# A change to a kernel

A Trainium2 kernel in raw Bass. Each change is traced through the code before it is run; then its result is given, and at the end why.

## The inputs

From the reference program:

~~~python
kernel_name = 'mk_xattn_ffn_d4_seqx_r8_7108c0'
~~~

The reference program's inputs, by name, type and shape:

~~~text
x: float32 [4, 512, 128]
ctx_1024: float32 [4, 77, 128]
mask_BxS2_bk0: bool [4, 77]
L0_xattn_Wq: float32 [128, 1024]
L0_xattn_Wk: float32 [128, 1024]
L0_xattn_Wv: float32 [128, 1024]
L0_xattn_Wo: float32 [1024, 128]
L0_xattn_bo: float32 [128]
L0_ffn_norm_weight: float32 [128]
L0_ffn_gate_weight: bfloat16 [8, 128]
L0_ffn_gate_bias: bfloat16 [8]
L0_ffn_mlp1_weight: bfloat16 [8, 256, 128]
L0_ffn_mlp1_bias: bfloat16 [8, 256]
L0_ffn_mlp2_weight: bfloat16 [8, 128, 128]
L0_ffn_mlp2_bias: bfloat16 [8, 128]
L1_xattn_wq_w: float32 [128, 128]
L1_xattn_wq_b: float32 [128]
L1_xattn_wk_w: float32 [128, 128]
L1_xattn_wk_b: float32 [128]
L1_xattn_wv_w: float32 [128, 128]
L1_xattn_wv_b: float32 [128]
L1_xattn_dense_w: float32 [128, 128]
L1_xattn_dense_b: float32 [128]
L1_ffn_Wr: float32 [128, 8]
L1_ffn_W1: float32 [8, 128, 512]
L1_ffn_W2: float32 [8, 512, 128]
L2_xattn_W: float32 [128, 256]
L2_xattn_b: float32 [128]
L2_ffn_W1: float32 [8, 128, 512]
L2_ffn_b1: float32 [8, 512]
L2_ffn_W2: float32 [8, 512, 128]
L2_ffn_b2: float32 [8, 128]
L3_xattn_W: float32 [128, 128]
L3_xattn_b: float32 [128]
L3_ffn_gate_w: float32 [8, 128]
L3_ffn_w1: float32 [8, 128, 128]
L3_ffn_w2: float32 [8, 128, 128]
L3_ffn_w3: float32 [8, 128, 128]
L3_ffn_w1s: float32 [1, 128, 128]
L3_ffn_w2s: float32 [1, 128, 128]
L3_ffn_w3s: float32 [1, 128, 128]
~~~

## The kernel

This version passes the check below. Parts that the changes do not touch are left out, as marked.

~~~python
import numpy as np
import concourse.bass as bass
from concourse import mybir
from contextlib import ExitStack
F32 = mybir.dt.float32
BF16 = mybir.dt.bfloat16
U8 = mybir.dt.uint8
I32 = mybir.dt.int32
ALU = mybir.AluOpType
ACT = mybir.ActivationFunctionType
AXX = mybir.AxisListType.X
P = 128
B, SEQ, D = 4, 512, 128
G, J = B, SEQ // P
T = G * J
M = 77
H = 16
DH0, DH1 = 64, D // H
HM = H * M
NK = -(-HM // P)
CH = [min(P, HM - P * k) for k in range(NK)]
HEADS = [(0, 5), (5, 10), (10, 16)]
E = 8
F = 512
FC = F // P
CAP = T * P // E
# ... lines 27 to 34 stand in the diff
STAGES = ["a0", "f0", "a1", "f1", "a2", "f2", "a3", "f3"]
HEADED = ["a0", "a1"]
SIGNALS = {k: [(s, G) for s in STAGES] for k in ("st", "ln")}
SIGNALS |= {k: [(s, G) for s in STAGES if s != "f2"] for k in ("xt", "xte")}
SIGNALS |= {"ve": [(s, 1) for s in STAGES], "rstd": [(s, G) for s in STAGES]}
SIGNALS |= {"nv": [(s, 2) for s in STAGES]}
SIGNALS |= {k: [(s, 3 * T) for s in HEADED] + [("a3", G)] for k in ("sc", "sub", "pt")}
SIGNALS |= {"out": [(s, T) for s in HEADED] + [("a2", G), ("a3", G)]}
SIGNALS |= {k: [(s, T) for s in HEADED] for k in ("sm", "rs")}
SIGNALS |= {"p": [(s, T - 1) for s in HEADED], "last": [(s, 1) for s in HEADED]}
SIGNALS |= {"mx": [(s, 3 * T) for s in HEADED], "exp": [("a0", T), ("a1", T), ("a3", G)],
            "pte": [("a0", 4 * T), ("a1", 4 * T), ("a3", G)], "xb": [("a0", G), ("a1", G), ("a2", G)],
            "x": [("a0", T), ("f0", G), ("a1", T), ("a2", G), ("a3", T), ("f3", 2 * G)],
            "q": [("a1", G), ("a3", G)], "qe": [("a1", G), ("a3", G)],
            "lg": [("f0", 1), ("f1", 1), ("f3", 1)], "lge": [("f0", 1), ("f1", 1), ("f3", 1)],
            "gap": [("f0", 1), ("f1", 1), ("a3", G), ("f3", 1)], "gexp": [("f0", 1), ("f1", 1), ("f3", 1)],
            "cs": [("f0", 1), ("f3", 1)], "ct": [("f0", 2), ("f3", 2)], "cte": [("f0", 2), ("f3", 2)],
            "dn": [("f0", E * G), ("f1", E), ("f2", 2 * NBLK), ("f3", NU)],
            "up": [("f0", E * G), ("f1", 2 * E), ("f2", 2 * NBLK), ("f3", NU)],
# ... lines 54 to 61 stand in the diff
SIGNALS |= {f"xs{k}": [("f1", 16), ("f2", 16)] if k < T // 4 else [("f2", 16)] for k in range(-(-NBLK // 4))}
FROM_ONE = ["h", "out"]
HORD = [0, 2, 4, 6, 1, 3, 5, 7, 8, 10, 12, 14, 9, 11, 13, 15]
def later(n):
    return not isinstance(n, int) or n > 0
class Steps:
    def __init__(self, eng, sem, base=0):
        self.eng, self.sem, self.base, self.n = eng, sem, base, 0
    def __call__(self, ins):
        self.n += 1
        ins.then_inc(self.sem, 1)
        self.eng.wait_ge(self.sem, self.base + self.n)
def build(nc, A, out):
    ctx = ExitStack()
    with ctx:
        def sb(name, shape, dt=F32):
            return ctx.enter_context(nc.sbuf_tensor(name, shape, dt))
        sems = {}
        def sem(name):
            stage, _, signal = name.partition("_")
            if stage in STAGES and signal in SIGNALS:
                name = signal
            if name not in sems:
                sems[name] = ctx.enter_context(nc.semaphore(name))
            return sems[name]
        def at(name, n):
            stage, _, signal = name.partition("_")
            base = 1 if name in FROM_ONE or (stage in STAGES and signal in FROM_ONE) else 0
            for s, count in SIGNALS.get(signal, ()) if stage in STAGES else ():
                if s == stage:
                    return sem(name), n + base
                base += count
            assert stage not in STAGES or signal not in SIGNALS, name
            return sem(name), n + base
        def wait_for(eng, name, n):
# ... lines 97 to 103 stand in the diff
        queT = grpque[:, 1, :, :]
        xc = grpque[:, :, :, :].rearrange("p a j n -> p (a j n)").bitcast(BF16).rearrange("p (t d) -> p t d", t=T)
        nrm = xnT[:, 0:2, :].rearrange("p a n -> p (a n)").bitcast(BF16).rearrange("p (t d) -> p t d", t=T)
        nT = xnT[:, 2:4, :].rearrange("p a n -> p (a n)").bitcast(BF16).rearrange("p (g n) -> p g n", g=G)
        ident = sb("ident", [P, P])
        identb = sb("identb", [P, P], BF16)
        ctxr = sb("ctxr", [M, B, D])
        ctxT = sb("ctxT", [P, B * M])
        prb = sb("prb", [P, 4, HM])
        prT = sb("prT", [P, 2, NK * P])
        R1 = sb("R1", [P, B * HM + B * NK * P])
        R2 = sb("R2", [P, B * HM + B * NK * P])
        R3 = sb("R3", [P, 2 * E * F])
        keys0 = R1[:, 0:B * HM].rearrange("p (b n) -> p b n", b=B)
        vals0 = R1[:, B * HM:].rearrange("p (b k n) -> p b k n", b=B, k=NK)
        keys1 = R2[:, 0:B * HM].rearrange("p (b n) -> p b n", b=B)
        vals1 = R2[:, B * HM:].rearrange("p (b k n) -> p b k n", b=B, k=NK)
        w1_l1 = R3[:, 0:E * F].rearrange("p (e n) -> p e n", e=E)
        w2_l1 = R3[:, E * F:].rearrange("p (e c n) -> p e c n", e=E, c=FC)
        w1_l2 = R1[:, 0:E * F].rearrange("p (e n) -> p e n", e=E)
        w2_l2 = R1[:, B * HM:B * HM + E * F].rearrange("p (e c n) -> p e c n", e=E, c=FC)
        w13_l3 = R2[:, 0:9 * 256].rearrange("p (e n) -> p e n", e=9)
        w2_l3 = R2[:, 9 * 256:9 * 384].rearrange("p (e n) -> p e n", e=9)
        wq = R3[:, 0:1024]
        wk = R3[:, 1024:2048]
        wv = R3[:, 2048:3072]
        wo = R3[:, 3072:4096].rearrange("p (c n) -> p c n", c=8)
        wqT = R3[:, 4096:5120].rearrange("p (c n) -> p c n", c=8)
        w4r = R3[:, 7584:8096].rearrange("p (a n) -> p a n", a=4)
        kT = R3[:, 5120:5120 + 8 * B * M].rearrange("p (c n) -> p c n", c=8)
        vT = prT[:, :, :].rearrange("p a n -> p (a n)")[:, 0:8 * B * M].rearrange("p (c n) -> p c n", c=8)
        vstage = R2[0:M, 0:B * H * D].rearrange("p (b h n) -> p b h n", b=B, h=H)
        prbf = prb[:, :, :].rearrange("p a n -> p (a n)")
# ... lines 137 to 154 stand in the diff
        back = prbf[:, 0:T * D].rearrange("p (t n) -> p t n", t=T)
        p3 = prbf[:, 2048:2048 + G * J * M].rearrange("p (g j m) -> p g j m", g=G, j=J)
        que2 = grpque[:, :, :, :].rearrange("p a j n -> p a (j n)")
        w4T = sb("w4T", [P, 4, D])
        w3T = sb("w3T", [P, 3, D])
        gw3r = sb("gw3r", [E, D])
        gw3T = sb("gw3T", [P, E])
        wr1 = sb("wr1", [P, E])
        gw0r = sb("gw0r", [E, D], BF16)
        gw0T = sb("gw0T", [P, E], BF16)
        m1r = R1[:, B * HM + F:B * HM + F + 1024].bitcast(BF16).rearrange("p (e n) -> p e n", e=E)
        m1T = sb("m1T", [P, E * 2, P], BF16)
        m2r = R1[:, B * HM + F + 1024:B * HM + F + 1536].bitcast(BF16).rearrange("p (e n) -> p e n", e=E)
# ... lines 168 to 174 stand in the diff
        b1T = sb("b1T", [P, E * FC])
        nwB = sb("nwB", [P, D])
        gbB = sb("gbB", [P, E], BF16)
        boB = sb("boB", [P, 3, D])
        cols = sb("cols", [P, 4])
        rowc = sb("rowc", [P, B, D])
        ypT = sb("ypT", [P, B * M])
        maskw = sb("maskw", [P, M], I32)
# ... lines 183 to 186 left out
        iota = sb("iota", [P, E])
# ... lines 188 to 205 left out
        gs = sb("gs", [P, 12, T])
        gi = sb("gi", [P, T], I32)
        oh = sb("oh", [P, 2, T, E])
        ohb = sb("ohb", [P, 2, T, E], BF16)
        pre = sb("pre", [P, 2, E + T, E])
        blkc = sb("blkc", [P, NBLK, E])
        tot = sb("tot", [P, E])
        nblk = sb("nblk", [P, 3, E])
        cmp = sb("cmp", [P, E, T])
        thr = sb("thr", [P, T])
        kio = sb("kio", [P, 32])
# ... lines 217 to 239 stand in the diff
        J_VW = J_V1 + 1
        J_VB = J_VW + 16
        J_W3 = J_VB + 3 * B
        J_SM = J_W3 + 1
        J_M1 = J_SM + 1
        J_M2 = J_M1 + 2
        J_SMB = J_M2 + 1
# ... lines 247 to 250 left out
        def _(sp):
# ... lines 252 to 272 left out
            sp.dma_start(m1br[:, :], A["L0_ffn_mlp1_bias"]).then_inc(sem("ld_small"), 16)
            for a in range(3):
                sp.dma_start(m2row[a * E:(a + 1) * E, :], A["L0_ffn_mlp2_bias"]).then_inc(sem("ld_later"), 16)
            sp.dma_start(wr1[:, :], A["L1_ffn_Wr"]).then_inc(sem("ld_later"), 16)
            sp.dma_start(nwB[:, :], A["L0_ffn_norm_weight"].rearrange("(a n) -> a n", a=1).partition_broadcast(P)
                         ).then_inc(sem("ld_later"), 16)
            sp.dma_start(gbB[:, :], A["L0_ffn_gate_bias"].rearrange("(a n) -> a n", a=1).partition_broadcast(P)
# ... lines 280 to 292 stand in the diff
                             ).then_inc(sem("vw_out"), 16)
            sp.wait_ge(*at("vw_out", 16 * B))
            sp.wait_ge(*at("zeroed", 16 * NZERO))
            sp.wait_ge(*at("prep_mm", J_M2 + 1))
            for b in range(B):
                sp.dma_start(vals0[:, b, 0:NK - 1, :], vwd[b, 0:(NK - 1) * P, :].rearrange("(k p) n -> p k n", p=P)
                             ).then_inc(sem("vw_in"), 16)
                sp.dma_start(vals0[0:CH[-1], b, NK - 1, :], vwd[b, (NK - 1) * P:HM, :]).then_inc(sem("vw_in"), 16)
# ... lines 301 to 307 left out
            sp.dma_start(b2pair, A["L2_ffn_b2"].rearrange("(a e) d -> a e d", a=1).partition_broadcast(P)
                         ).then_inc(sem("ld_b2"), 16)
            for n, (w1, w3, w2) in enumerate([("w1", "w3", "w2"), ("w1s", "w3s", "w2s")]):
                e0, ne = (0, E) if n == 0 else (E, 1)
                sp.dma_start(w13_l3[:, e0:e0 + ne, 0:P], A["L3_ffn_" + w1].rearrange("e d n -> d e n")
                             ).then_inc(sem("ld_w_l3"), 16)
                sp.dma_start(w13_l3[:, e0:e0 + ne, P:2 * P], A["L3_ffn_" + w3].rearrange("e d n -> d e n")
# ... lines 315 to 335 stand in the diff
                    "p (b j) d -> p b j d", b=B)[:, g, :, :]).then_inc(sem("stored"), 16)
            sp.wait_ge(*at("stored", 16 * G))
        @block.gpsimd
        def _(pool):
            for name in FROM_ONE:
# ... lines 341 to 350 stand in the diff
            c(pool.affine_select(out=blk[:, :], in_=blk[:, :], compare_op=ALU.is_ge, fill=0.0,
                                 base=0, pattern=[[-DH1, H]], channel_multiplier=1))
            c(pool.affine_select(out=blk[:, :], in_=blk[:, :], compare_op=ALU.is_ge, fill=0.0,
                                 base=DH1 - 1, pattern=[[DH1, H]], channel_multiplier=-1))
            c(pool.memset(onesb[:, :], 1.0))
            c(pool.affine_select(out=lower[:, :], in_=onesb[:, :], compare_op=ALU.is_gt, fill=0.0,
                                 base=0, pattern=[[1, P]], channel_multiplier=-1))
            c(pool.iota(i32[:, :], pattern=[[1, 32]], base=0, channel_multiplier=0))
            c(pool.tensor_copy(kio[:, :], i32[:, :]))
            c(pool.tensor_scalar(iota[:, :], kio[:, 0:E], float(E), None, ALU.subtract))
            c(pool.tensor_scalar(thr[:, :], kio[:, 0:T], float(P), None, ALU.mult))
            c(pool.iota(i32[:, 0:T], pattern=[[P, T]], base=T * P, channel_multiplier=1))
            c(pool.tensor_copy(tok[:, :], i32[:, 0:T]))
            c(pool.memset(lowE[:, :, :], 1.0))
            c(pool.affine_select(out=lowE[:, :, :], in_=lowE[:, :, :], compare_op=ALU.is_gt, fill=0.0,
                                 base=0, pattern=[[1, E], [-1, E]], channel_multiplier=0))
            c(pool.memset(sel[:, :, :], 0.0))
            for a in range(3):
                c(pool.affine_select(out=sel[:, :, :], in_=sel[:, :, :], compare_op=ALU.not_equal, fill=1.0,
                                     base=-E * a, pattern=[[-1, E], [0, P]], channel_multiplier=1))
            c(pool.memset(pre[:, :, :, :], 0.0))
            def pow_rstd(name):
                pool.wait_ge(*at(name + "_ve", 1))
                for g in range(G):
                    pool.tensor_tensor(rstd[:, J * g:J * (g + 1)], ve[:, J * g:J * (g + 1)],
                                       nhalf[:, J * g:J * (g + 1)], ALU.pow).then_inc(sem(name + "_rstd"), 1)
            def attention(name, bias):
                def scale(g, j):
                    t = J * g + j
                    pool.wait_ge(*at(name + "_rs", t + 1))
                    pool.tensor_tensor(prb[:, j, :].rearrange("p (h m) -> p h m", h=H),
# ... lines 382 to 384 left out
                def group(g, first):
                    pool.wait_ge(*at(name + "_ln", G))
                    pool.tensor_tensor(X4(g), X4(g), boB[:, bias, :].unsqueeze(1).to_broadcast([P, J, D]),
# ... lines 388 to 392 left out
                with pool.Fori(1, G) as g:
# ... lines 394 to 400 left out
            assert c.n == NCONST
# ... lines 402 to 408 left out
            with pool.Fori(0, G) as g:
                for e in range(E):
                    n = E * g + e
                    pool.wait_ge(*at("f0_sg", n + 1))
                    pool.wait_ge(*at("f0_wl", n + 1))
                    pool.tensor_tensor(hid[:, e % 4, :], hid[:, e % 4, :], sig[:, e % 4, :],
                                       ALU.mult).then_inc(sem("f0_act"), 1)
            pow_rstd("a1")
            attention("a1", 1)
            def dispatch(name, rows):
# ... lines 419 to 432 stand in the diff
            pool.tensor_copy(b2first[:, :], b2pair[:, 0, :]).then_inc(sem("b2p"), 1)
            pool.wait_ge(*at("b2p", 1))
            for e in range(E):
# ... lines 436 to 442 stand in the diff
                pool.tensor_tensor(X4(g), X4(g), rowc[:, g, :].unsqueeze(1).to_broadcast([P, J, D]),
                                   ALU.add).then_inc(sem("a2_xb"), 1)
            pow_rstd("f2")
            dispatch("f2", rows2)
            one_bc = ones1[:, :].to_broadcast([P, F])
            def first2(k, a):
                e = pool.value_load(tabi[0:1, k, a:a + 1], min_val=0, max_val=E - 1)
                if later(k):
                    pool.wait_ge(*at("f2_up", 2 * k + a - 1))
# ... lines 452 to 463 stand in the diff
        def _(pe):
            job = [0]
            def begin(n):
                assert n == job[0]
                if n >= 8:
                    pe.wait_ge(*at("prep_ev", n - 7))
                return n % 8
            def end(ins):
                ins.then_inc(sem("prep_mm"), 1)
# ... lines 473 to 479 stand in the diff
                i = pe.transpose(bank[k][:, b * M:(b + 1) * M], ctxr[:, b, :], ident[0:M, 0:M])
            end(i)
            pe.wait_ge(*at("ld_wq", 16))
            for a in range(2):
                k = begin(J_WQ + a)
                for c in range(4):
                    i = pe.transpose(b4(k)[:, c, :], wq[:, (4 * a + c) * P:(4 * a + c + 1) * P], ident[:, :])
# ... lines 487 to 499 left out
            for a in range(4):
                i = pe.transpose(b4(k)[:, a, :], w4r[:, a, :], ident[:, :])
# ... lines 502 to 513 left out
            for b in range(B):
                for q in range(4):
                    k = begin(J_VW + 4 * b + q)
                    for a, h in enumerate(HORD[4 * q:4 * q + 4]):
                        o = DH0 * (h % 2)
                        i = mm(b4(k)[0:M, a, :], vT[o:o + DH0, h // 2, b * M:(b + 1) * M], wo[o:o + DH0, h // 2, :])
                    end(i)
            for b in range(B):
                pe.wait_ge(*at("vblk", b + 1))
                for q in range(3):
                    k = begin(J_VB + 3 * b + q)
                    for kk in range(4 * q, min(4 * q + 4, NK)):
                        i = mm(b4(k)[0:CH[kk], kk % 4, :], vblk[:, b % 2, kk * P:kk * P + CH[kk]], w4T[:, 3, :])
# ... lines 527 to 529 left out
            for a in range(3):
                i = pe.transpose(b4(k)[:, a, :], w3r[:, a, :], ident[:, :])
# ... lines 532 to 534 left out
            pe.transpose(bank[k][:, 0:E], gw3r[:, :], ident[0:E, 0:E])
            end(pe.transpose(bank[k][:, E:E + E * FC], b1r[:, :], ident[0:E * FC, 0:E * FC]))
# ... lines 537 to 555 left out
            for b in range(B):
                i = mm(b4(k)[:, b, :], csB[:, b, :], w3T[:, 1, :])
# ... lines 558 to 561 left out
            pe.wait_ge(*at("consts", NCONST))
            def turn(name):
                for g in range(G):
# ... lines 565 to 567 left out
                    for j in range(J):
                        i = pe.transpose(b4(6 + g % 2)[:, j, :], xn[:, J * g + j, :], ident[:, :])
                    i.then_inc(sem(name + "_xt"), 1)
            def attention(name, keys, vals, q_first):
# ... lines 572 to 579 left out
                def turned(g, j, first, last=False):
                    t = J * g + j
                    pe.wait_ge(*(at(name + "_last", 1) if last else at(name + "_p", t + 1)))
                    for q in range(3):
                        if not first:
                            pe.wait_ge(*at(name + "_pte", 4 * t - 3 + (q if q < 2 else 3)))
                        for k in range(4 * q, min(4 * q + 4, NK)):
                            i = pe.transpose(b4(3 + q)[0:CH[k], k % 4, :], prb[:, j, k * P:k * P + CH[k]], ident[:, :])
                        i.then_inc(sem(name + "_pt"), 1)
                def values(g, j, first):
# ... lines 590 to 594 left out
                    for k in range(NK):
                        if k in (0, 4, 8, 9):
                            pe.wait_ge(*at(name + "_pte", 4 * t + {0: 1, 4: 2, 8: 3, 9: 4}[k]))
                        i = mm(bank[6][:, 0:D], prT[0:CH[k], j % 2, k * P:(k + 1) * P],
# ... lines 599 to 616 left out
                with pe.Fori(1, G) as g:
# ... lines 618 to 655 left out
            def f0_down(g, e):
# ... lines 657 to 659 left out
                for j in range(J):
                    i = mm(b4(6)[:, j, :], hid[:, e % 4, j * P:(j + 1) * P], m2T[:, e, :], e == 0 and j == 0,
                           e == E - 1 and j == J - 1)
                i.then_inc(sem("f0_dn"), 1)
                if e == 0:
                    for j in range(J):
                        mm(b4(6)[:, j, :], CT.rearrange("p (t n) -> p t n", t=T)[:, J * g + j, :], m2row[:, :],
# ... lines 667 to 681 left out
            with pe.Fori(1, G) as g:
# ... lines 683 to 692 left out
                o = bank[4][:, 0:T * E]
                mm(o, lower[:, :], ohb[:, 0, :, :].rearrange("p t e -> p (t e)"), True, False)
                mm(o, onesb[:, :], ohb[:, 1, :, :].rearrange("p t e -> p (t e)"), False, True)
                mm(bank[3][:, 0:E], onesb[:, :], ohb[:, 0, T - 1, :], True, False)
                mm(bank[3][:, 0:E], onesb[:, :], ohb[:, 1, T - 1, :], False, True).then_inc(sem(name + "_rk"), 1)
            def turn_rows(name, srt, n):
                for g in range(0, n, 4):
                    pe.wait_ge(*at(f"{name}_xs{g // 4}", 16))
# ... lines 701 to 707 stand in the diff
                    pe.wait_ge(*at("f1_w1", 2 * i + a + 1))
                    for q in range(2):
                        if later(i):
                            pe.wait_ge(*at("f1_h", 4 * i + 2 * a + q - 3))
                        for c in range(2):
                            r = mm(bank[2 * a + q][:, c * CAP:(c + 1) * CAP],
                                   wsel1[:, a, (2 * q + c) * P:(2 * q + c + 1) * P],
                                   srtT[:, 0:T * P].rearrange("p (u n) -> p u n", n=CAP)[:, 2 * i + a, :])
                        r.then_inc(sem("f1_up"), 1)
                def down(i, a, last=False):
                    pe.wait_ge(*at("f1_w2", 2 * i + a + 1))
                    pe.wait_ge(*at("f1_h", 4 * i + 2 * a + 2))
                    if later(i):
                        pe.wait_ge(*at("f1_y", 2 * i + a - 1))
                    for r in range(2):
                        for c in range(FC):
                            x = mm(b4(4 + a)[:, r, :], hid1[:, a, c, r * P:(r + 1) * P], wsel2[:, a, c, :],
# ... lines 725 to 729 left out
                with pe.Fori(1, E // 2) as i:
# ... lines 731 to 735 left out
            def experts2():
                def up(k, a):
# ... lines 738 to 740 left out
                    for c in range(FC):
                        r = mm(b4(a)[:, c, :], wsel1[:, a, c * P:(c + 1) * P],
                               srtT[:, :].rearrange("p (k n) -> p k n", n=P)[:, k, :])
                    r.then_inc(sem("f2_up"), 1)
                def down(k, a):
                    pe.wait_ge(*at("f2_w2", 2 * k + a + 1))
                    pe.wait_ge(*at("f2_h", 2 * k + a + 1))
                    if later(k):
                        pe.wait_ge(*at("f2_y", 2 * k + a - 1))
                    for c in range(FC):
                        x = mm(bank[4 + a][:, 0:D], hid2[:, a, c, :], wsel2[:, a, c, :], c == 0, c == FC - 1)
# ... lines 752 to 755 left out
                with pe.Fori(1, NBLK) as k:
# ... lines 757 to 760 left out
                down(NBLK - 1, 1)
            turn("f1")
# ... lines 763 to 767 left out
            rank("f1")
            turn_rows("f1", srt1, T)
            pe.wait_ge(*at("f1_bte", 4))
            experts1()
            pe.wait_ge(*at("f1_y", E))
            turn("a2")
            for g in range(G):
                pe.wait_ge(*at("a2_xte", g + 1))
                for j in range(J):
                    i = mm(b4(g)[:, j, :], xnT[:, g, j * P:(j + 1) * P], w3T[:, 0, :])
                i.then_inc(sem("a2_out"), 1)
            pe.wait_ge(*at("a2_x", G))
            rank("f2")
            turn_rows("f2", srt2, NBLK)
            pe.wait_ge(*at("f2_bte", 6))
            experts2()
            pe.wait_ge(*at("f2_y", 2 * NBLK))
# ... lines 785 to 800 left out
            def a3_turned(g):
# ... lines 802 to 804 left out
                for j in range(J):
                    i = pe.transpose(b4(6 + g % 2)[0:M, j, :], p3[:, g, j, :], ident[:, :])
                i.then_inc(sem("a3_pt"), 1)
            def a3_values(g):
# ... lines 809 to 811 left out
                for j in range(J):
                    i = mm(b4(g % 2)[:, j, :], prT[0:M, g % 2, j * P:(j + 1) * P], ctxr[:, g, :])
# ... lines 814 to 841 left out
            def f3_down(n, s, e, g):
# ... lines 843 to 845 left out
                for j in range(J):
                    i = mm(b4(6)[:, j, :], hid[:, s, j * P:(j + 1) * P], w2_l3[:, e, :], e in (0, E) and j == 0,
# ... lines 848 to 873 left out
            with pe.Fori(1, G - 1) as g:
# ... lines 875 to 878 left out
        def _(act):
# ... lines 880 to 891 left out
            for a in range(2):
                k = ready(J_WQ + a)
                ev(wqT[:, 4 * a:4 * a + 4, :], b4(k))
# ... lines 895 to 901 left out
            ev(w4T[:, :, :], b4(k))
# ... lines 903 to 912 left out
            for b in range(B):
                for q in range(4):
                    k = ready(J_VW + 4 * b + q)
                    r = HORD[4 * q]
                    ev(vstage[:, b, r:r + 7:2, :], b4(k)[0:M, :, :])
            act.wait_ge(*at("vw_out", 16 * B))
            for b in range(B):
                for q in range(3):
                    k = ready(J_VB + 3 * b + q)
                    if q < 2:
                        ev(vals1[:, b, 4 * q:4 * q + 4, :], b4(k))
                    else:
                        ev(vals1[:, b, 8, :], b4(k)[:, 0, :], inc=False)
                        ev(vals1[0:CH[9], b, 9, :], b4(k)[0:CH[9], 1, :])
            k = ready(J_W3)
            ev(w3T[:, :, :], b4(k)[:, 0:3, :])
# ... lines 929 to 940 left out
            ev(rowc[:, :, :], b4(k), 1.0 / M)
# ... lines 942 to 952 left out
            def attention(name, q_first):
# ... lines 954 to 957 left out
                def evac(g, j, first):
# ... lines 959 to 961 left out
                    for q in range(3):
# ... lines 963 to 966 left out
                        else:
                            act.activation(prT[:, j % 2, 8 * P:9 * P], b4(5)[:, 0, :], ACT.Copy
                                           ).then_inc(sem(name + "_pte"), 1)
                            act.activation(prT[0:CH[9], j % 2, 9 * P:10 * P], b4(5)[0:CH[9], 1, :], ACT.Copy
# ... lines 971 to 988 left out
                with act.Fori(1, G) as g:
# ... lines 990 to 1004 left out
            act.activation(pad[:, :], ident[:, 0:1], ACT.Sigmoid)
# ... lines 1006 to 1012 left out
            def f0_unit(g, e):
# ... lines 1014 to 1024 left out
                act.activation(sig[:, e % 4, :], mlpg[:, s, :], ACT.Sigmoid, scale=ALPHA).then_inc(sem("f0_sg"), 1)
            for e in range(E):
                f0_unit(0, e)
            with act.Fori(1, G) as g:
                for e in range(E):
                    f0_unit(g, e)
            act.activation(pad[:, :], ident[:, 0:1], ACT.Exp)
# ... lines 1032 to 1041 left out
            turned("f1")
            gates_exp("f1")
            rows_turned("f1", T)
# ... lines 1045 to 1053 left out
            with act.Fori(1, E // 2) as i:
# ... lines 1055 to 1057 left out
            rows_turned("f2", NBLK)
            def relu2(k, a):
# ... lines 1060 to 1063 left out
                for c in range(FC):
                    i = act.activation(hid2[:, a, c, :], b4(a)[:, c, :], ACT.Relu,
# ... lines 1066 to 1070 left out
            with act.Fori(1, NBLK) as k:
# ... lines 1072 to 1104 left out
            with act.Fori(0, G) as g:
# ... lines 1106 to 1108 left out
        def _(dve):
# ... lines 1110 to 1117 left out
            def norm(name, dst=xn):
# ... lines 1119 to 1125 left out
                dve.tensor_scalar(nv[:, 4, :], nv[:, 2, :], 1.0 / D, LN_EPS, ALU.mult, ALU.add
# ... lines 1127 to 1132 left out
                elif name == "f2":
# ... lines 1134 to 1147 left out
            dve.wait_ge(*at("consts", NCONST))
# ... lines 1149 to 1170 left out
            dve.tensor_tensor(rowc[:, :, :], rowc[:, :, :], bc3(boB[:, 2, :], [P, B, D], 1), ALU.add
# ... lines 1172 to 1174 left out
            def attention(name, following):
# ... lines 1176 to 1190 left out
                def add(g, j):
# ... lines 1192 to 1195 left out
                    dve.tensor_tensor(X[:, t, :], bank[6][:, 0:D], X[:, t, :], ALU.add).then_inc(sem(name + "_x"), 1)
# ... lines 1197 to 1218 left out
                with dve.Fori(1, G) as g:
                    group(g, False)
                add(G - 1, 0)
                sums(G - 1, J - 1, False)
                dve.wait_ge(*at(name + "_rs", T))
                dve.tensor_tensor(prb[:, J - 1, :].rearrange("p (h m) -> p h m", h=H),
                                  prb[:, J - 1, :].rearrange("p (h m) -> p h m", h=H),
                                  bc3(rs[:, (J - 1) % 2, :], [P, H, M], 2), ALU.mult).then_inc(sem(name + "_last"), 1)
                for j in range(1, J):
                    add(G - 1, j)
# ... lines 1229 to 1236 stand in the diff
                c(dve.tensor_tensor(tA[:, :, :], src, bc3(gs[:, m, :], [P, T, E], 2), ALU.is_equal))
                c(dve.tensor_tensor(tA[:, :, :], tA[:, :, :], bc3(iota[:, :], [P, T, E], 1), ALU.mult))
                c(dve.tensor_reduce(gs[:, 11, :], tA[:, :, :], AXX, ALU.min))
                c(dve.tensor_tensor(dst, bc3(iota[:, :], [P, T, E], 1), bc3(gs[:, 11, :], [P, T, E], 2), ALU.is_equal))
            def top_two(c, src, m):
                top(c, src, oh[:, 0, :, :], m)
                c(dve.scalar_tensor_tensor(lg2[:, :, :], oh[:, 0, :, :], MASKED, src, ALU.mult, ALU.add))
# ... lines 1244 to 1246 left out
            for g in range(G):
                dve.wait_ge(*at("f0_sq", g + 1))
                dve.tensor_scalar(gs[:, 0, J * g:J * (g + 1)], gs[:, 4, J * g:J * (g + 1)], 1.0 / D, LN_EPS,
# ... lines 1250 to 1299 left out
            def f0_sum(g):
                dve.wait_ge(*at("f0_dn", E * (g + 1)))
                c = Steps(dve, sem("f0_fin"), g)
                dve.tensor_scalar(accb[:, :, :], b4(6), 1.0, None, ALU.mult).then_inc(sem("f0_ob"), 1)
                dve.wait_ge(*at("f0_ob", g + 1))
                c(dve.tensor_tensor(accb[:, :, :], accb[:, :, :], grp(xc[:, :, :], g), ALU.add))
                dve.tensor_tensor(grp(X[:, :, :], g), accb[:, :, :], grp(X[:, :, :], g), ALU.add
# ... lines 1307 to 1318 left out
            with dve.Fori(1, G) as g:
# ... lines 1320 to 1326 left out
            attention("a1", "f1")
# ... lines 1328 to 1345 left out
                dve.tensor_copy(ohb[:, 0, :, :], oh[:, 0, :, :])
                dve.tensor_tensor(ohb[:, 1, :, :], pre[:, 0, E:, :], oh[:, 0, :, :], ALU.subtract
                                  ).then_inc(sem(name + "_pre"), 1)
                dve.wait_ge(*at(name + "_rk", 1))
                dve.tensor_copy(tot[:, :], bank[3][:, 0:E])
                c(dve.tensor_copy(tA[:, :, :], bank[4][:, 0:T * E].rearrange("p (t e) -> p t e", t=T)))
            def chosen(c, m):
# ... lines 1353 to 1359 stand in the diff
                i.then_inc(sem(name + "_add"), 1)
                dve.wait_ge(*at(name + "_add", g + 1))
            norm("f1")
            c = Steps(dve, sem("f1_c"))
            gates("f1", c)
            top(c, lg[:, :, :], oh[:, 0, :, :], 2)
            ranks("f1", c)
            chosen(c, 3)
            c(dve.tensor_scalar(gs[:, 4, :], gs[:, 3, :], float(CAP), None, ALU.is_lt))
# ... lines 1369 to 1378 stand in the diff
                if later(i):
                    dve.wait_ge(*at("f1_up", 4 * i + 2 * a - 2))
                copy_at(wsel1[:, a, :], w1_l1[:, 2 * i + a, :]).then_inc(sem("f1_w1"), 1)
                if later(i):
                    dve.wait_ge(*at("f1_dn", 2 * i + a - 1))
                copy_at(wsel2[:, a, :, :], w2_l1[:, 2 * i + a, :, :]).then_inc(sem("f1_w2"), 1)
            def result1(i, a):
                dve.wait_ge(*at("f1_dn", 2 * i + a + 1))
                copy_at(res1.rearrange("p (u r) d -> p u r d", r=2)[:, 2 * i + a, :, :], b4(4 + a)[:, 0:2, :]
                        ).then_inc(sem("f1_y"), 1)
            weights1(0, 0)
            weights1(0, 1)
            with dve.Fori(1, E // 2) as i:
# ... lines 1392 to 1397 left out
            for g in range(G):
                summed("f1", g, lambda t: gs[:, 9, t:t + 1])
                stats("a2", g)
            norm("a2")
            for g in range(G):
                dve.wait_ge(*at("a2_out", g + 1))
                dve.wait_ge(*at("a2_xb", g + 1))
                dve.tensor_tensor(grp(X[:, :, :], g), b4(g), grp(X[:, :, :], g), ALU.add).then_inc(sem("a2_x"), 1)
                dve.wait_ge(*at("a2_x", g + 1))
                stats("f2", g)
            norm("f2")
            dve.wait_ge(*at("f2_ln", G))
            c = Steps(dve, sem("f2_c"))
            c(dve.tensor_tensor(gs[:, 0, :], xn[:, :, 0], xn[:, :, 1], ALU.add))
# ... lines 1412 to 1423 left out
            c(dve.tensor_scalar(gs[:, 2, :], gi[:, :], -float(E), None, ALU.add))
            c(dve.tensor_tensor(oh[:, 0, :, :], bc3(iota[:, :], [P, T, E], 1), bc3(gs[:, 2, :], [P, T, E], 2),
                                ALU.is_equal))
            ranks("f2", c)
            c(dve.tensor_tensor(cmp[:, :, 0:T], bc3(tot[:, :], [P, E, T], 2), bc3(thr[:, :], [P, E, T], 1), ALU.is_gt))
            c(dve.tensor_reduce(nblk[:, 0, :], cmp[:, :, 0:T], AXX, ALU.add))
            c(dve.tensor_tensor(cmp[:, :, 0:E], lowE[:, :, :], bc3(nblk[:, 0, :], [P, E, E], 1), ALU.mult))
            c(dve.tensor_reduce(nblk[:, 1, :], cmp[:, :, 0:E], AXX, ALU.add))
            c(dve.tensor_tensor(nblk[:, 2, :], nblk[:, 1, :], nblk[:, 0, :], ALU.add))
# ... lines 1433 to 1440 stand in the diff
            c(dve.tensor_scalar(tab[:, 0, :], tab[:, 0, :], E - 1.0, None, ALU.min))
            c(dve.tensor_scalar(tab[:, 1, :], tab[:, 0, :], E - 1.0, -float(E), ALU.is_equal, ALU.mult))
            c(dve.scalar_tensor_tensor(tab[:, 1, :], tab[:, 0, :], 1.0, tab[:, 1, :], ALU.add, ALU.add))
            dve.tensor_copy(tabi[:, :, 0], tab[:, 0, :])
            dve.tensor_copy(tabi[:, :, 1], tab[:, 1, :]).then_inc(sem("tabi"), 1)
            dve.wait_ge(*at("tabi", 1))
            dve.wait_ge(*at("ld_w2_l2", 16))
            dve.wait_ge(*at("b2p", E + 1))
            def second2(k, a):
# ... lines 1450 to 1453 left out
                if a == 0:
                    copy_at(res2[:, k, :], b2pair[:, e, :]).then_inc(sem("f2_bi"), 1)
            def result2(k, a):
# ... lines 1457 to 1459 left out
                else:
                    dve.wait_ge(*at("f2_y", 2 * k + 1))
                dve.tensor_tensor(res2[:, k, :], bank[4 + a][:, 0:D], res2[:, k, :], ALU.add
                                  ).then_inc(sem("f2_y"), 1)
            second2(0, 0)
            second2(0, 1)
            with dve.Fori(1, NBLK) as k:
# ... lines 1467 to 1470 left out
            result2(NBLK - 1, 0)
            result2(NBLK - 1, 1)
            for g in range(G):
                summed("f2", g, lambda t: 0.5)
# ... lines 1475 to 1489 left out
            def a3_add(g):
                dve.wait_ge(*at("a3_out", g + 1))
                for j in range(J):
                    dve.scalar_tensor_tensor(X[:, J * g + j, :], b4(g % 2)[:, j, :],
# ... lines 1494 to 1517 left out
            def f3_sum(n, g, k):
# ... lines 1519 to 1521 left out
                dve.tensor_tensor(grp(X[:, :, :], g), b4(6), grp(X[:, :, :], g), ALU.add
# ... lines 1523 to 1546 left out
            with dve.Fori(1, G - 1) as g:
# ... lines 1548 to 1556 left out
def kernel(**inputs):
# ... lines 1558 to 1561 left out
    for name in _INS:
# ... lines 1563 to 1566 left out
        args[name] = nc.dram_tensor("in_" + name, a.shape, mybir.dt.from_np(a.dtype), kind="ExternalInput").ap()
    out = nc.dram_tensor("out_0", (B, SEQ, D), F32, kind="ExternalOutput").ap()
# ... lines 1569 to 1571 left out
~~~

## The check

Each version is built for the chip and then run in the instruction-level simulator with its race detector on. The run must end, and the outputs must be finite and agree with the reference within bounds. A version can fail by a data race, a semaphore race, a deadlock, NaN or inf, wrong values, a read of memory that it has not written, or a refusal by the build. The simulator fills memory that was never written with NaN and refuses most reads of bytes that still belong to an earlier tile.

## Change 1, to the kernel above

~~~diff
--- before.py
+++ after.py
@@ -27,8 +27,9 @@
 LN_EPS = 1e-5
 LIMIT, ALPHA = 7.0, 1.702
 MASKED = -1e30
-NZERO = T // 4 + 6
-NCONST = 25
+NZERO = 3
+NCONST = 26
+DW = D + 4
 NBLK = (T * P + E * (P - 1)) // P
 NU = G + E * G
 C3 = 3 * E
@@ -54,8 +55,8 @@
             "h": [("f1", 2 * E), ("f2", 2 * NBLK)]}
 SIGNALS |= {k: [("f1", E), ("f2", 2 * NBLK)] for k in ("w1", "w2")}
 SIGNALS |= {"y": [("f1", E), ("f2", 2 * NBLK)]}
-SIGNALS |= {"yst": [("f1", 16 * E), ("f2", 16 * NBLK)], "put": [("f1", 16 * T), ("f2", 16 * T)]}
-SIGNALS |= {f"got{g}": [("f1", 16 * J), ("f2", 16 * J)] for g in range(G)}
+SIGNALS |= {"yst": [("f1", 16 * T), ("f2", 16 * NBLK)], "put": [("f1", 16 * T), ("f2", 16 * T)]}
+SIGNALS |= {f"got{g}": [("f1", 16), ("f2", 16)] for g in range(G)}
 SIGNALS |= {"idx": [("f1", 1), ("f2", 1)], "rk": [("f1", 1), ("f2", 1)], "pre": [("f1", 1), ("f2", 1)],
             "bt": [("f1", 4), ("f2", 6)], "bte": [("f1", 4), ("f2", 6)],
             "add": [("f1", G), ("f2", G)]}
@@ -97,7 +98,8 @@
             if not isinstance(n, int) or n > 0:
                 eng.wait_ge(*at(name, n))
         X = sb("X", [P, T, D])
-        xn = sb("xn", [P, T, D])
+        xr = sb("xr", [P, T, DW])
+        xn = xr[:, :, 0:D]
         xnT = sb("xnT", [P, G, SEQ])
         grpque = sb("grpque", [P, 2, J, P])
         grpT = grpque[:, 0, :, :]
@@ -137,18 +139,18 @@
         kvT1 = prbf[:, 0:2 * B * M].rearrange("p (a n) -> p a n", a=2)
         vblk = prbf[:, 640:640 + 2 * HM].rearrange("p (a n) -> p a n", a=2)
         w3r = prbf[:, 3712:4096].rearrange("p (a n) -> p a n", a=3)
-        zero = R1[:, B * HM:B * HM + F]
+        blank = R1[:, B * HM + 2048:B * HM + 2048 + NBLK * DW].rearrange("p (k n) -> p k n", k=NBLK)
         csB = prbf[:, 3200:3200 + B * P].rearrange("p (b n) -> p b n", b=B)
         CT = prbf[0:C3, 0:T * P // 2].bitcast(BF16)
         Csp = prbf[:, 1024:1024 + T * C3 // 2].bitcast(BF16).rearrange("p (t c) -> p t c", t=T)
         hid = prbf[:, 2048:2048 + 4 * SEQ].rearrange("p (a n) -> p a n", a=4)
-        sig = xn[:, :, :].rearrange("p t d -> p (t d)").rearrange("p (a n) -> p a n", a=4)
+        sig = xr[:, :, :].rearrange("p t d -> p (t d)")[:, 0:4 * SEQ].rearrange("p (a n) -> p a n", a=4)
         mlpg = prT[:, 0, 0:2 * SEQ].rearrange("p (a n) -> p a n", a=2)
         mlpl = prT[:, 1, 0:2 * SEQ].rearrange("p (a n) -> p a n", a=2)
-        srt1 = R2[:, 3456:3456 + T * D].rearrange("p (k n) -> p k n", k=T)
-        res1 = R2[:, 5504:5504 + T * D].rearrange("p (k n) -> p k n", k=T)
-        srt2 = R3[:, 0:NBLK * D].rearrange("p (k n) -> p k n", k=NBLK)
-        res2 = R3[:, NBLK * D:2 * NBLK * D].rearrange("p (k n) -> p k n", k=NBLK)
+        srt1 = R2[:, 3456:3456 + T * DW].rearrange("p (k n) -> p k n", k=T)
+        res1 = R2[:, 5568:5568 + T * D].rearrange("p (k n) -> p k n", k=T)
+        srt2 = R3[:, 0:NBLK * DW].rearrange("p (k n) -> p k n", k=NBLK)
+        res2 = R3[:, NBLK * DW:NBLK * (DW + D)].rearrange("p (k n) -> p k n", k=NBLK)
         srtT = prbf[:, 0:NBLK * P]
         hid1 = prbf[:, 2048:2048 + 2 * FC * 256].rearrange("p (a c n) -> p a c n", a=2, c=FC)
         hid2 = prbf[:, NBLK * P:NBLK * P + 2 * FC * P].rearrange("p (a c n) -> p a c n", a=2, c=FC)
@@ -168,7 +170,7 @@
         m2T = sb("m2T", [P, E, P])
         wsel1 = m1T[:, :, :].rearrange("p a n -> p (a n)").bitcast(F32).rearrange("p (a n) -> p a n", a=2)
         wsel2 = m2T[:, :, :].rearrange("p (a c) n -> p a c n", a=2)
-        b2pair = R2[:, 7552:7552 + E * D].rearrange("p (e n) -> p e n", e=E)
+        b2pair = R2[:, 7616:7616 + E * D].rearrange("p (e n) -> p e n", e=E)
         m1br = sb("m1br", [E, 2 * P], BF16)
         m1bT = sb("m1bT", [P, 2, E])
         b1r = sb("b1r", [E * FC, P])
@@ -217,23 +219,25 @@
         lowE = sb("lowE", [P, E, E])
         tab = sb("tab", [P, 2, NBLK])
         tabi = sb("tabi", [P, NBLK, 2], I32)
-        idx = sb("idx", [P, 2, T], I32)
+        idx = sb("idx", [P, T], I32)
         tok = sb("tok", [P, T])
         accb = sb("accb", [P, J, D], BF16)
         m2row = sb("m2row", [C3, D], BF16)
         sel = sb("sel", [C3, E, P], BF16)
         b2first = sb("b2first", [P, D])
         i32 = sb("i32", [P, 32], I32)
-        rows1 = nc.dram_tensor("rows1", [2 * T * P, D], F32, kind="Internal").ap()
-        outs1 = nc.dram_tensor("outs1", [T * P, D], F32, kind="Internal").ap()
-        rows2 = nc.dram_tensor("rows2", [NBLK * P, D], F32, kind="Internal").ap()
-        outs2 = nc.dram_tensor("outs2", [NBLK * P, D], F32, kind="Internal").ap()
+        rows1 = nc.dram_tensor("rows1", [2 * T * P, DW], F32, kind="Internal").ap()
+        outs1 = nc.dram_tensor("outs1", [2 * T * P, D], F32, kind="Internal").ap()
+        rows2 = nc.dram_tensor("rows2", [NBLK * P, DW], F32, kind="Internal").ap()
+        outs2 = nc.dram_tensor("outs2", [(T + NBLK) * P, D], F32, kind="Internal").ap()
         vwd = nc.dram_tensor("vwd", [B, HM, D], F32, kind="Internal").ap()
         bank = [ctx.enter_context(nc.psum_tensor(f"bank{i}", [P, 512], F32)) for i in range(8)]
         def b4(i):
             return bank[i][:, :].rearrange("p (j n) -> p j n", j=4)
         def bb(i):
             return bank[i][:, :].bitcast(BF16).rearrange("p (j n) -> p j n", j=8)
+        def grp(tile, g):
+            return tile.rearrange("p (g j) d -> p g (j d)", g=G)[:, g, :].rearrange("p (j d) -> p j d", j=J)
         block = ctx.enter_context(nc.Block())
         J_CTX, J_WQ, J_K, J_A, J_W4, J_V = 0, 1, 3, 11, 27, 28
         J_K1, J_V1 = J_V + 8, J_V + 9
@@ -280,13 +284,12 @@
                          ).then_inc(sem("ld_later"), 16)
             sp.dma_start(maskw[:, :], A["mask_BxS2_bk0"].rearrange("(a n) -> a n", a=1).partition_broadcast(P)
                          ).then_inc(sem("ld_later"), 16)
-            sp.wait_ge(*at("consts", 2))
-            z = zero[:, :].rearrange("p (k d) -> p k d", d=D)
-            for rows, n in ((rows1, T), (rows2, NBLK)):
-                for k in range(0, n, 4):
-                    m = min(4, n - k)
-                    sp.dma_start(rows[k * P:(k + m) * P, :].rearrange("(k p) d -> p k d", p=P), z[:, 0:m, :]
-                                 ).then_inc(sem("zeroed"), 16)
+            sp.wait_ge(*at("consts", 5))
+            sp.dma_start(rows1[0:T * P, :].rearrange("(k p) d -> p k d", p=P), blank[:, 0:T, :]
+                         ).then_inc(sem("zeroed"), 16)
+            sp.dma_start(outs1[0:T * P, :].rearrange("(k p) d -> p k d", p=P), blank[:, 0:T, 0:D]
+                         ).then_inc(sem("zeroed"), 16)
+            sp.dma_start(rows2.rearrange("(k p) d -> p k d", p=P), blank[:, :, :]).then_inc(sem("zeroed"), 16)
             for b in range(B):
                 sp.wait_ge(*at("prep_ev", J_VW + 4 * (b + 1)))
                 sp.dma_start(vwd[b, :, :].rearrange("(h m) n -> m h n", h=H), vstage[:, b, :, :]
@@ -315,21 +318,18 @@
                              ).then_inc(sem("ld_w_l3"), 16)
                 sp.dma_start(w2_l3[:, e0:e0 + ne, :], A["L3_ffn_" + w2].rearrange("e d n -> d e n")
                              ).then_inc(sem("ld_w_l3"), 16)
-            def sorted_rows(name, n_it, rows, srt, res, outs, per):
+            def sorted_rows(name, n, rows, srt, outs):
                 sp.wait_ge(*at(name + "_put", 16 * T))
-                n = n_it * per
                 for k in range(0, n, 4):
                     m = min(k + 4, n)
                     sp.dma_start(srt[:, k:m, :], rows[k * P:m * P, :].rearrange("(k p) d -> p k d", p=P)
                                  ).then_inc(sem(f"{name}_xs{k // 4}"), 16)
-                y = 1 if name == "f1" else 2
-                with sp.Fori(0, n_it) as k:
-                    sp.wait_ge(*at(name + "_y", y * k + y))
-                    sp.dma_start(outs.rearrange("(k r p) d -> p k r d", p=P, r=per)[:, k, :, :],
-                                 res.rearrange("p (k r) d -> p k r d", r=per)[:, k, :, :]
-                                 ).then_inc(sem(name + "_yst"), 16)
-            sorted_rows("f1", E, rows1, srt1, res1, outs1, 2)
-            sorted_rows("f2", NBLK, rows2, srt2, res2, outs2, 1)
+                sp.wait_ge(*at(name + "_yst", 16 * n))
+                for g in range(G):
+                    sp.dma_start(grp(back, g), outs[J * g * P:J * (g + 1) * P, :].rearrange("(j p) d -> p j d", p=P)
+                                 ).then_inc(sem(f"{name}_got{g}"), 16)
+            sorted_rows("f1", T, rows1, srt1, outs1)
+            sorted_rows("f2", NBLK, rows2, srt2, outs2)
             with sp.Fori(0, G) as g:
                 sp.wait_ge(*at("f3_x", G + g + 1))
                 sp.dma_start(out.rearrange("b (j p) d -> p b j d", p=P)[:, g, :, :], X[:, :, :].rearrange(
@@ -341,10 +341,11 @@
                 pool.sem_inc(sem(name), 1)
             c = Steps(pool, sem("consts"))
             c(pool.memset(ident[:, :], 0.0))
-            c(pool.memset(zero[:, :], 0.0))
             c(pool.affine_select(out=ident[:, :], in_=ident[:, :], compare_op=ALU.not_equal, fill=1.0,
                                  base=0, pattern=[[-1, P]], channel_multiplier=1))
             c(pool.tensor_copy(identb[:, :], ident[:, :]))
+            c(pool.memset(blank[:, :, :], 0.0))
+            c(pool.iota(blank[:, :, D:D + 1].bitcast(I32), pattern=[[P, NBLK], [0, 1]], base=T * P, channel_multiplier=1))
             c(pool.memset(nhalf[:, :], -0.5))
             c(pool.memset(ones1[:, :], 1.0))
             c(pool.memset(blk[:, :], 1.0))
@@ -419,14 +420,12 @@
                 pool.wait_ge(*at(name + "_idx", 1))
                 pool.wait_ge(*at("zeroed", 16 * NZERO))
                 for t in range(T):
-                    pool.indirect_dma_start(out=rows, out_offset=bass.IndirectOffsetOnAxis(ap=idx[:, 0, t:t + 1], axis=0),
-                                            in_=xn[:, t, :], in_offset=None).then_inc(sem(name + "_put"), 16)
-            def collect(name, n, outs):
-                pool.wait_ge(*at(name + "_yst", 16 * n))
-                for t in range(T):
-                    pool.indirect_dma_start(out=back[:, t, :], out_offset=None, in_=outs,
-                                            in_offset=bass.IndirectOffsetOnAxis(ap=idx[:, 1, t:t + 1], axis=0)
-                                            ).then_inc(sem(f"{name}_got{t // J}"), 16)
+                    pool.indirect_dma_start(out=rows, out_offset=bass.IndirectOffsetOnAxis(ap=idx[:, t:t + 1], axis=0),
+                                            in_=xr[:, t, :], in_offset=None).then_inc(sem(name + "_put"), 16)
+            def returned(name, k, srt, res, outs):
+                pool.indirect_dma_start(out=outs, out_offset=bass.IndirectOffsetOnAxis(
+                    ap=srt[:, k, D:D + 1].bitcast(I32), axis=0), in_=res[:, k, :], in_offset=None
+                    ).then_inc(sem(name + "_yst"), 16)
             pow_rstd("f1")
             dispatch("f1", rows1)
             pool.wait_ge(*at("ld_b2", 16))
@@ -436,7 +435,10 @@
                 pool.tensor_tensor(b2pair[:, e, :], b2pair[:, e, :], b2pair[:, e + 1, :] if e + 1 < E else b2first[:, :],
                                    ALU.add).then_inc(sem("b2p"), 1)
                 pool.wait_ge(*at("b2p", e + 2))
-            collect("f1", E, outs1)
+            for u in range(E):
+                pool.wait_ge(*at("f1_y", u + 1))
+                returned("f1", 2 * u, srt1, res1, outs1)
+                returned("f1", 2 * u + 1, srt1, res1, outs1)
             pow_rstd("a2")
             for g in range(G):
                 pool.wait_ge(*at("a2_ln", g + 1))
@@ -452,12 +454,13 @@
                 pool.tensor_tensor(wsel1[:, a, :], w1_l2[:, e, :], one_bc, ALU.mult).then_inc(sem("f2_w1"), 1)
             pool.wait_ge(*at("tabi", 1))
             pool.wait_ge(*at("ld_w1_l2", 16))
-            first2(0, 0)
-            first2(0, 1)
-            with pool.Fori(1, NBLK) as k:
-                first2(k, 0)
-                first2(k, 1)
-            collect("f2", NBLK, outs2)
+            for k in range(NBLK + 2):
+                if k < NBLK:
+                    first2(k, 0)
+                    first2(k, 1)
+                if k >= 2:
+                    pool.wait_ge(*at("f2_y", 2 * (k - 1)))
+                    returned("f2", k - 2, srt2, res2, outs2)
             pow_rstd("a3")
             pow_rstd("f3")
         @block.tensor
@@ -473,7 +476,7 @@
                 job[0] += 1
             def mm(o, l, r, start=True, stop=True):
                 return pe.matmul(o, l, r, start=start, stop=stop)
-            pe.wait_ge(*at("consts", 4))
+            pe.wait_ge(*at("consts", 3))
             pe.wait_ge(*at("ld_ctx", 16))
             k = begin(J_CTX)
             for b in range(B):
@@ -701,7 +704,7 @@
                     if g >= 8:
                         pe.wait_ge(*at(name + "_bte", g // 4 - 1))
                     for k in range(g, min(g + 4, n)):
-                        i = pe.transpose(b4(6 + g // 4 % 2)[:, k - g, :], srt[:, k, :], ident[:, :])
+                        i = pe.transpose(b4(6 + g // 4 % 2)[:, k - g, :], srt[:, k, 0:D], ident[:, :])
                     i.then_inc(sem(name + "_bt"), 1)
             def experts1():
                 def up(i, a):
@@ -1229,8 +1232,6 @@
                 dve.wait_ge(*at(name + "_x", T))
                 stats(following, G - 1)
             attention("a0", "f0")
-            def grp(tile, g):
-                return tile.rearrange("p (g j) d -> p g (j d)", g=G)[:, g, :].rearrange("p (j d) -> p j d", j=J)
             dve.wait_ge(*at("ld_later", 112))
             def top(c, src, dst, m):
                 c(dve.tensor_reduce(gs[:, m, :], src, AXX, ALU.max))
@@ -1353,7 +1354,7 @@
                 c(dve.tensor_tensor(tA[:, :, :], tA[:, :, :], oh[:, 0, :, :], ALU.mult))
                 c(dve.tensor_reduce(gs[:, m, :], tA[:, :, :], AXX, ALU.add))
             def summed(name, g, weight):
-                dve.wait_ge(*at(f"{name}_got{g}", 16 * J))
+                dve.wait_ge(*at(f"{name}_got{g}", 16))
                 for j in range(J):
                     t = J * g + j
                     i = dve.scalar_tensor_tensor(X[:, t, :], back[:, t, :], weight(t), X[:, t, :], ALU.mult, ALU.add)
@@ -1369,10 +1370,10 @@
             c(dve.tensor_scalar(gs[:, 5, :], gs[:, 11, :], float(E), float(CAP), ALU.add, ALU.mult))
             c(dve.tensor_tensor(gs[:, 6, :], gs[:, 5, :], gs[:, 3, :], ALU.add))
             c(dve.tensor_tensor(gs[:, 9, :], gs[:, 4, :], gs[:, 2, :], ALU.mult))
-            c(dve.tensor_scalar(idx[:, 1, :], gs[:, 6, :], T * P - 1.0, None, ALU.min))
+            c(dve.tensor_scalar(xr[:, :, D].bitcast(I32), tok[:, :], -float(T * P), None, ALU.add))
             c(dve.tensor_tensor(gs[:, 6, :], gs[:, 6, :], tok[:, :], ALU.subtract))
             c(dve.tensor_tensor(gs[:, 6, :], gs[:, 6, :], gs[:, 4, :], ALU.mult))
-            dve.tensor_tensor(idx[:, 0, :], gs[:, 6, :], tok[:, :], ALU.add).then_inc(sem("f1_idx"), 1)
+            dve.tensor_tensor(idx[:, :], gs[:, 6, :], tok[:, :], ALU.add).then_inc(sem("f1_idx"), 1)
             dve.wait_ge(*at("ld_w1_l1", 16))
             dve.wait_ge(*at("ld_w2_l1", 16))
             def weights1(i, a):
@@ -1433,8 +1434,7 @@
             c(dve.tensor_scalar(nblk[:, 1, :], nblk[:, 1, :], float(P), None, ALU.mult))
             c(dve.tensor_tensor(tA[:, :, :], tA[:, :, :], bc3(nblk[:, 1, :], [P, T, E], 1), ALU.add))
             chosen(c, 4)
-            dve.tensor_copy(idx[:, 1, :], gs[:, 4, :])
-            dve.tensor_copy(idx[:, 0, :], gs[:, 4, :]).then_inc(sem("f2_idx"), 1)
+            dve.tensor_copy(idx[:, :], gs[:, 4, :]).then_inc(sem("f2_idx"), 1)
             c(dve.tensor_tensor(blkc[:, :, :], bc3(kio[:, 0:NBLK], [P, NBLK, E], 2),
                                 bc3(nblk[:, 2, :], [P, NBLK, E], 1), ALU.is_ge))
             c(dve.tensor_reduce(tab[:, 0, :], blkc[:, :, :], AXX, ALU.add))
~~~

### Trace

1. The diff, in order.
- Constants: `NZERO = 3`, `NCONST = 26`, `DW = D + 4` (132).
- `yst` for f1 becomes 16*T; each `got{g}` becomes 16 per stage.
- `xr` [P, T, 132] is new, with `xn` as its first 128 columns; `sig` is now a flat slice of `xr`.
- `zero` gives way to `blank` in R1; `srt1` and `srt2` widen in place; `res1`, `res2`, `b2pair` move.
- `idx` is halved; `rows1`, `rows2` get 132 columns; `outs1`, `outs2` grow; `grp` moves up.
- sync: three initialising DMAs after `consts` 5; plain loads of `back` replace the gathers.
- gpsimd: `blank` memset and iota; scatters through `returned`; the f2 loop is unrolled.
- tensor: waits `consts` 3; transposes read `0:D`. vector: `summed` waits 16; column D of `xr` is written.

2. Sizes. T = 16, E = 8, CAP = 256, NBLK = 3064 // 128 = 23, HM = 1232, B*HM = 4928. R1 and R2 hold 10048 columns, R3 8192. `blank` covers 6976 to 6976 + 3036 = 10012, inside R1. `m1r` is 5440..6464 and `m2r` 6464..6976, so both end where `blank` starts. `srt1` is 3456..5568, `res1` 5568..7616, `b2pair` 7616..8640. `w2_l3` ends at 3456. `srt2` is 0..3036 of R3 and `res2` 3036..5980. No live pair of these overlaps.

3. Who else writes `blank`'s bytes? `vals0` starts at column 4928 and is loaded on sync only after `sp.wait_ge(*at("zeroed", 16 * NZERO))`, 48, and exactly three DMAs add 16 each. `w2_l2` shares these columns too; its load is left out, but it belongs after attention on `vals0`. So the reads of `blank` finish before its first printed overwriter.

4. Constants counted. One memset leaves and a memset plus an iota arrive: 25 + 1 = 26. Order: ident memset 1, select 2, identb 3, blank memset 4, iota 5. sync waits 5 and the PE waits 3, at which `ident` is complete. `Steps` waits after each instruction, so the iota cannot be overtaken by the memset in column 128. Numbered waits on `consts` in the omitted lines, if any, cannot be seen.

5. Iota values: 2048 + 128k + p. For k = 0 they start at 2048; for k = 22, p = 127 the value is 4991. `outs2` has (16 + 23)*128 = 4992 rows. For f1 k stops at 15, giving 4095, and `outs1` has 4096 rows. In bounds at both ends. The column goes through a same-size int32 view, and the DMAs between fp32 tensors copy its bits without a cast.

6. f1 indices. `tok` is 2048 + 128t + p; column D gets `tok - 2048`, the token number, written as int32. A kept token goes to its slot below 2048; a dropped one has factor `gs[:, 4]` = 0 and goes to row `tok`, in 2048..4095 of `rows1`. Only rows 0..2047 are loaded to `srt1`. A filled slot therefore carries its token number and an empty one keeps 2048 + slot. Are destinations repeated? Token numbers are unique and so are the spill rows, across all sixteen scatters. The Trainium skill's DMA page warns that repeated destination indices in one scatter lose writes; none repeats here.

7. Is column D there before the scatter reads it? The write goes through `c(...)`, which waits for it, before `f1_idx` is raised; gpsimd waits `f1_idx`. For f2 nothing rewrites column D. Printed writers of `xn` reach only `0:D`. `sig` overlays flat 0..2047, which includes these columns, but it belongs to f0, before the f1 write. Token numbers therefore survive into f2, where token order in `xn` is the same.

8. Dropped rows: are `outs1` rows left unwritten? `outs1[0:T*P]` is zeroed by the second DMA, and `dispatch` waits `zeroed` 48 before gpsimd goes on to any `returned`. Weight `gs[:, 9]` is zero there, times a finite zero. In f2 every token is placed in some block, so rows 0..2047 of `outs2` are all written by 23 scatters. The 23 blocks are enough by the formula of NBLK.

9. f1 return, u = 0: wait `f1_y` 1, scatter rows 0 and 1. u = 7: wait 8, scatter 14 and 15. `result1` writes both rows per increment. `srt1` column D was loaded before the PE transposes that waited `xs`; those lead to `bte`, matmuls, `dn`, `y`. The offset read is thus ordered. Sixteen scatters give 256 = `16 * n`; f2's base is 256 and adds 16*23 = 368. Only totals are awaited, so shared completion counts cannot mislead the wait.

10. Loading `back` (prbf 0..2048) over `srtT` (0..2944): sync waits all `yst`, hence all `y`, hence all matmuls that read `srtT`. `hid1` starts at 2048, disjoint. Each `got{g}` receives one DMA, 16, matching `summed`. Row (j p) of group g goes to `back[p, J*g+j]`, the same mapping as token 128t + p. `grp` merges j and d, which is contiguous for `back`; applied to the padded `xn` it would not be, and no printed line does that. Omitted lines of `norm` cannot be settled.

11. Does the f2 unrolled loop hang? k = 0 and 1 only prepare weights. k = 2: `first2(2, 0)` waits up 3, `first2(2, 1)` waits up 4, both from blocks 0 and 1. Then it waits `f2_y` 2, which needs block 0's downs; these need at most weights of block 1, or block 2 if the PE runs one block ahead, and all are already given. k = 12: y 22, block 10. k = 23: y 44, block 21; k = 24: y 46, block 22. `result2` raises `f2_y` twice per block, 46 in all. No wait runs backwards. PE loop order is left out, but its tail `down(NBLK - 1, 1)` fits one block ahead.

12. The unroll issues 46 `pool.value_load` calls where four stood. Could the builder run out of registers? The Trainium skill does not say how many there are, and no printed line shows whether each load holds one for good. This stays an open risk of refusal.

13. Legality. Scatters are issued by gpsimd, the engine the skill's DMA page assigns to indirect transfers. No GpSimd operand is in PSUM. New DRAM rows have 132 columns on both sides: `xr[:, t, :]` into `rows`, `rows` into `srt`; `res[:, k, :]` is 128 into a 128-wide `outs`. The PE reads `srt[:, k, 0:D]`, so the integer column never enters a matmul.

14. Space. `xr` adds 16*4*4 = 256 bytes per partition and `idx` gives back 64, net 192. The full total cannot be formed with tensors left out.

15. Later overwrites. `norm("a2")` rewrites `xn` only after `summed("f1")`, which follows `got`, `yst` and `put`, so the scatter's reads have ended. `srt2` covers layer 1 weights that the vector engine finished reading before `f2_idx`. Both are ordered.

16. Weighing. Sizes, counts and indices agree everywhere printed. The riskiest new access is the offset read of `srt[:, k, D:D+1]`, closed by `pool.wait_ge(*at("f2_y", 2 * (k - 1)))` and its f1 twin. What remains is a builder limit on registers, or an unseen flattening of `xn`, either of which would be a refusal. The forecast is a pass.

Verdict before the run: it passes the check (chance of passing: 75 in 100).

### Result

The version read memory that it had not written, or went out of bounds.

~~~text
RuntimeError: Attempt to read data for sbuf tensor xr (id: 7) accessed memory that's partially uninitialized
~~~

## Trying a fix

The message says that a read of `xr` met bytes of which only part had been written; it names no instruction. `dispatch` now sends `xr[:, t, :]`, all `DW` = 132 columns, where it used to send the 128 of `xn`. Norm results fill 0 to 127 and the changed `dve.tensor_scalar` fills only column D = 128. No printed line sets out to fill 129 to 131. `sig` leaves values there by accident in f0, but its flat range stops at 2048 and t = 15 starts at 15*132 = 1980, so it reaches column 67 of that token block. The last f1 scatter therefore reads three unwritten columns. A repair must define the whole padding before `f1_idx`. Widening the existing write does so for both dispatches without altering any count.

~~~diff
--- before.py
+++ after.py
@@ -1371,5 +1371,6 @@
             c(dve.tensor_tensor(gs[:, 6, :], gs[:, 5, :], gs[:, 3, :], ALU.add))
             c(dve.tensor_tensor(gs[:, 9, :], gs[:, 4, :], gs[:, 2, :], ALU.mult))
-            c(dve.tensor_scalar(xr[:, :, D].bitcast(I32), tok[:, :], -float(T * P), None, ALU.add))
+            c(dve.tensor_scalar(xr[:, :, D:DW].bitcast(I32), bc3(tok[:, :], [P, T, DW - D], 2), -float(T * P), None,
+                                ALU.add))
             c(dve.tensor_tensor(gs[:, 6, :], gs[:, 6, :], tok[:, :], ALU.subtract))
             c(dve.tensor_tensor(gs[:, 6, :], gs[:, 6, :], gs[:, 4, :], ALU.mult))
~~~

The write now covers columns 128 to 131 of every token block, and `Steps` waits for it before `f1_idx` lets the scatters start. Column D keeps the same token number, and the other three copies are never used as offsets or by the transposes. No semaphore count or space changes. The remaining risks are the broadcast operand, the unrolled `value_load` calls and a later fault in the return path that this read hid. A pass is likelier than not. Chance of passing: 77 in 100.

The patched version passed the check.

The run confirms that no unwritten bytes are now read; it ran in the simulator, not on a chip. It cures the reported read: every column sent has a writer. The data used are the same, no order is added and no part of the change is given up. "A repair must define the whole padding before `f1_idx`" is too strong: moving only columns 0 to D would also avoid the read. That was not run.

## Why change 1 failed

The rule is that of the stated check: a DMA's read of unwritten SBUF bytes, as in these scatters, is refused, whether or not the bytes are used later. Before the change the source was `xn[:, t, :]` from a tile exactly D wide, so there was no padding to miss. On a chip, stale padding would only be copied into unused columns, by the printed code (not run), so only the checker objects.

The trace in hindsight. Step 7 went wrong. It asked whether "column D" was there before the scatter read it and stopped at that one column. It noted that `sig` covers flat 0..2047, but its claim that this range "includes these columns" is false at t = 15, whose column D is flat 2108.

Step 13 then quoted "`xr[:, t, :]` into `rows`" as 132 columns on both sides. That compared widths and assumed the source was written. Step 16 was wrong in turn to leave only a register limit or a flattening of `xn` as open risks. Step 2 has a slip that did not matter: `m1r` ends at 6464, and only `m2r` ends where `blank` starts, at 6976.

The 46 `value_load` calls, step 12's open risk, stand unchanged in the patched version, which was built and passed. Of the deciding steps, 5, 9 and 11 hold: the offset values, the `yst` totals and the order of the unrolled loop.

To carry over. When a tile is padded and a DMA moves the full padded row, find a writer for every column, in the last row too. An overlay laid flat over the tile may cover the padding of all rows but the last.
